# A change to a kernel

A Trainium2 kernel in Tile for eight cores. Each change is traced through the code before it is run; then its result is given, and at the end why.

## The inputs

From the reference program:

~~~python
kernel_name = 'mk_recurrent_d1_jaxref_r4_f7f2bd'
_drawn_inputs = setup_float32
def setup_float32(seed: int=0):
    np.random.seed(seed)
    _w = jnp.asarray
    def _L0_attn_setup():
        import jax, jax.numpy as jnp
        import numpy as np
        B, S, HMODEL = (2, 1024, 512)
        NH, HD, K = (16, 128, 4)
        RMS_EPS = 1e-05
        L2_EPS = 1e-06
        def causal_conv_silu(x, w):
            Kw = w.shape[1]
            xp = jnp.pad(x, ((0, 0), (Kw - 1, 0), (0, 0)))
            out = sum((w[:, i] * xp[:, i:i + x.shape[1], :] for i in range(Kw)))
            return jax.nn.silu(out)
        def l2norm(x):
            return x * jax.lax.rsqrt(jnp.sum(x * x, axis=-1, keepdims=True) + L2_EPS)
        key = jax.random.key(0)
        ks = jax.random.split(key, 10)
        def p(k, shape, std=0.02):
            return jax.random.normal(k, shape, jnp.float32) * std
        return {'x': jax.random.normal(ks[0], (B, S, HMODEL), jnp.float32), 'Wq': p(ks[1], (NH * HD, HMODEL)), 'Wk': p(ks[2], (NH * HD, HMODEL)), 'Wv': p(ks[3], (NH * HD, HMODEL)), 'Wb': p(ks[4], (NH, HMODEL)), 'Wo': p(ks[5], (HMODEL, NH * HD)), 'conv_q': p(ks[6], (NH * HD, K), 0.3), 'conv_k': p(ks[7], (NH * HD, K), 0.3), 'conv_v': p(ks[8], (NH * HD, K), 0.3), 'rms_w': jnp.ones((HD,), jnp.float32)}
    _L0_attn_in = _L0_attn_setup()
    def _L0_ffn_setup():
        import jax, jax.numpy as jnp
        import numpy as np
        DIM_IN = 512
        DIM_HIDDEN = 2048
        key = jax.random.key(0)
        k_x, k_g, k_u, k_d = jax.random.split(key, 4)
        s_in = 1.0 / np.sqrt(DIM_IN)
        s_hid = 1.0 / np.sqrt(DIM_HIDDEN)
        x = jax.random.normal(k_x, (4, 512, DIM_IN), dtype=jnp.float32)
        w_gate = jax.random.uniform(k_g, (DIM_HIDDEN, DIM_IN), jnp.float32, -s_in, s_in)
        w_up = jax.random.uniform(k_u, (DIM_HIDDEN, DIM_IN), jnp.float32, -s_in, s_in)
        w_down = jax.random.uniform(k_d, (DIM_IN, DIM_HIDDEN), jnp.float32, -s_hid, s_hid)
        return {'x': x, 'w_gate': w_gate, 'w_up': w_up, 'w_down': w_down}
    _L0_ffn_in = _L0_ffn_setup()
    _d = {'L0_attn_x': _L0_attn_in['x'], 'L0_attn_Wq': _L0_attn_in['Wq'], 'L0_attn_Wk': _L0_attn_in['Wk'], 'L0_attn_Wv': _L0_attn_in['Wv'], 'L0_attn_Wb': _L0_attn_in['Wb'], 'L0_attn_Wo': _L0_attn_in['Wo'], 'L0_attn_conv_q': _L0_attn_in['conv_q'], 'L0_attn_conv_k': _L0_attn_in['conv_k'], 'L0_attn_conv_v': _L0_attn_in['conv_v'], 'L0_attn_rms_w': _L0_attn_in['rms_w'], 'L0_ffn_w_gate': _L0_ffn_in['w_gate'], 'L0_ffn_w_up': _L0_ffn_in['w_up'], 'L0_ffn_w_down': _L0_ffn_in['w_down']}
    _x0 = _d['L0_attn_x']
    _d['L0_attn_x'] = jax.random.normal(jax.random.fold_in(jax.random.key(0), 1), (2, 1024, 512), dtype=_x0.dtype)
    del _x0
    return _d
def setup_float32(seed=0):
    import zlib
    import numpy as np
    out = dict(_drawn_inputs(seed))
    spreads = {'L0_attn_rms_w': (1.0, 0.6)}
    factors = {'L0_attn_Wb': 4.337}
    for name, (base, spread) in spreads.items():
        noise = np.random.default_rng([zlib.crc32(name.encode()), seed]).standard_normal(out[name].shape)
        drawn = base * np.exp(spread * noise) if base else spread * noise
        out[name] = jnp.asarray(drawn.astype(out[name].dtype))
    for name, factor in factors.items():
        out[name] = (out[name] * factor).astype(out[name].dtype)
    return out
def setup_inputs():
    return {k: jnp.asarray(v).astype(jnp.bfloat16) for k, v in setup_float32(0).items()}
~~~

## The kernel

This version passes the check below. Parts that the changes do not touch are left out, as marked.

~~~python
import numpy as np
import ml_dtypes
import concourse.tile as tile
import concourse.bass as bass
from concourse import mybir
from contextlib import ExitStack
BF = mybir.dt.bfloat16
F32 = mybir.dt.float32
A = mybir.ActivationFunctionType
OP = mybir.AluOpType
PSUM = bass.MemoryType.PSUM
DRAM = bass.MemoryType.DRAM
NH = 4
HALF = 512
GROUPS = [list(range(8))]
PIECES = [((0, 1, 2, 3), 64), ((4, 5), 32), ((6, 7), 32)]
def input_shard_spec():
    hs = ("core_b", "hbm")
    return {
        "L0_attn_Wq": (hs, None),
        "L0_attn_Wk": (hs, None),
        "L0_attn_Wv": (hs, None),
        "L0_attn_Wb": (hs, None),
        "L0_attn_conv_q": (hs, None),
        "L0_attn_conv_k": (hs, None),
        "L0_attn_conv_v": (hs, None),
    }
def _constants():
    p = np.arange(128)
    ident = np.eye(128, dtype=np.float32)
    id32 = (p[:, None] % 32 == np.arange(32)[None, :]).astype(np.float32)
    s, t = p[:, None], p[None, :]
    up = -(s < t).astype(np.float32)
    mt = (s <= t).astype(np.float32)
    gsel = (p[:, None] // 32 == np.arange(4)[None, :]).astype(np.float32)
    tt, ss = p[:, None] % 32, np.arange(32)[None, :]
    mk = [((((tt ^ ss) >> l) == 1) & (tt > ss)).astype(np.float32) for l in range(5)]
    return np.concatenate([ident, id32, up, mt, gsel] + mk, axis=1).astype(ml_dtypes.bfloat16)
class Buf:
    def __init__(self, pool):
        self.pool, self.users, self.slot = pool, [], None
class Task:
    def __init__(self, opts, fn, deps, bufs, lat):
        self.opts, self.fn, self.deps, self.bufs, self.lat = opts, fn, deps, bufs, lat
        self.succ, self.prio, self.start, self.end, self.eng = [], 0.0, None, None, None
class Plan:
    def __init__(self, pools, ready):
        self.tasks, self.pools, self.free = [], {k: [0.0] * n for k, n in pools.items()}, dict(ready)
    def add(self, opts, fn, deps=(), bufs=(), lat=0.0):
        t = Task(opts, fn, [d for d in deps if d is not None], list(bufs), lat)
        for d in t.deps:
            d.succ.append(t)
        for b in t.bufs:
            b.users.append(t)
        self.tasks.append(t)
        return t
    @staticmethod
    def edge(d, e):
        if d.eng == e and e == "T":
            return 0.0
        if d.lat:
            return d.lat
        return 0.2 if d.eng == "T" else 0.1
# ... lines 64 to 120 left out
def kernel(tc, ins, outs):
    E = mybir.EngineType
    with tc.manual_schedule(engines={E.PE, E.Activation, E.DVE, E.Pool, E.SP}):
        _body(tc, ins, outs)
def _body(tc, ins, outs):
    nc = tc.nc
    out = outs[0]
    V, S, G, PE = nc.vector, nc.scalar, nc.gpsimd, nc.tensor
    cb_np = _constants()
    cb_d = nc.inline_tensor(cb_np, name="cbt")
    with ExitStack() as ctx:
        P = ctx.enter_context(tc.tile_pool(name="persist", bufs=1))
        PD = ctx.enter_context(tc.tile_pool(name="bounce", bufs=1, space=DRAM))
        PP = ctx.enter_context(tc.tile_pool(name="banks", bufs=1, space=PSUM))
# ... lines 135 to 137 left out
        cb = P.tile([128, 580], BF, name="cb")
        S.dma_start(out=cb[:], in_=cb_d[:, :])
        ident, id32, upm, mtm, gsel = cb[:, 0:128], cb[:, 128:160], cb[:, 160:288], cb[:, 288:416], cb[:, 416:420]
        mk = [cb[:, 420 + 32 * l:452 + 32 * l] for l in range(5)]
        wT = P.tile([128, 3, 4, 512], BF, name="wT")
        WI = {"k": 0, "v": 1, "q": 2}
        AQ = P.tile([128, 32, 128], BF, name="AQ")
        xs = [AQ[:, 16 * h:16 * h + 16, :].rearrange("p (a b) c -> p a (b c)", a=4) for h in range(2)]
        cw = P.tile([128, 3, 4, 4], BF, name="cw")
        wb = P.tile([4, 512], BF, name="wb")
        rmsw_b = P.tile([128, 1], BF, name="rmsw_b")
        xo = P.tile([128, 2, 512], BF, name="xo")
        zc = P.tile([128, 6], BF, name="zc")
        V.memset(zc[:], 0.0)
        scr = [PD.tile([128, 2, 1027], BF, name=f"scr{j}") for j in range(4)]
        def load_x(h, t, n):
            nc.sync.dma_start(out=xs[h][:, t:t + n],
                              in_=xf[bass.ds(boff + h * HALF + t * 128, n * 128), :].rearrange("(t p) d -> p t d", p=128))
# ... lines 156 to 161 left out
        S.dma_start(out=wb[:], in_=ins["L0_attn_Wb"][:, :])
# ... lines 163 to 165 left out
        S.dma_start(out=rmsw_b[:], in_=ins["L0_attn_rms_w"].rearrange("(p o) -> p o", o=1))
# ... lines 167 to 173 left out
        wgT = P.tile([128, 4, 2048], BF, name="wgT")
        wuT = P.tile([128, 4, 2048], BF, name="wuT")
        wdT = P.tile([128, 16, 512], BF, name="wdT")
        woT = P.tile([128, 16, 512], BF, name="woT")
        ones = P.tile([128, 1], BF, name="ones")
        zeros = P.tile([128, 128], BF, name="zeros")
        G_half = P.tile([128, 16], F32, name="phalf")
        mhalf = P.tile([128, 4], F32, name="mhalf")
# ... lines 182 to 185 left out
        warm = P.tile([128, 1], BF, name="warm")
        S.activation(out=warm[:], in_=ones[:], func=A.Silu)
        xnT = P.tile([128, 4, 1024], BF, name="xnT")
        hT = xnT[:].rearrange("p a (b c) -> p (a b) c", c=256)
        xoT = P.tile([128, 4, 256], BF, name="xoT")
# ... lines 191 to 194 left out
        QT = P.tile([128, NH, 1024], BF, name="QT")
        Kh = P.tile([128, 8, NH, 128], BF, name="Kh")
        Vh = P.tile([128, 8, NH, 128], BF, name="Vh")
        epq = P.tile([128, 8, NH], F32, name="epq")
        sb = P.tile([128, 8, NH], F32, name="sb")
        be = P.tile([128, 8, NH], F32, name="be")
        th = P.tile([128, 8, NH], F32, name="th")
        ssk = P.tile([128, 8, NH], F32, name="ssk")
        se = P.tile([128, 8, NH], F32, name="se")
        rk = P.tile([128, 8, NH], F32, name="rk")
        so = P.tile([128, 8, NH], F32, name="so")
        s2 = P.tile([128, 8, NH], F32, name="s2")
        ro = P.tile([128, 8, NH], F32, name="ro")
        halo = P.tile([128, 4, 3], BF, name="halo")
        Wd = P.tile([128, NH, 4, 128], BF, name="Wd")
        Wst = P.tile([128, 32, 32], BF, name="Wst")
        wbT = P.tile([128, 4, 4], BF, name="wbT")
        rmsw = P.tile([128, 1], F32, name="rmsw")
        cwf = P.tile([128, 4, 4], F32, name="cwf")
        cwm = P.tile([128, 4, 8, 4], BF, name="cwm")
        cst = P.tile([128, 32], BF, name="cst")
        jk = P.tile([128, 128], BF, name="jk")
        jv = P.tile([128, 128], BF, name="jv")
        mv = P.tile([128, 10, 2], F32, name="mv")
        lst = P.tile([128, 10, 6], F32, name="lst")
        lve = P.tile([128, 10], F32, name="lve")
        lrs = P.tile([128, 10], F32, name="lrs")
        lnb = P.tile([128, 10], F32, name="lnb")
        shapes = {
            "pre": ([128, 4, 515], 2), "stk": ([128, 2, 4, HALF], 3), "kv": ([128, 4, 128], 3), "KT": ([128, 4, 128], 5),
            "xn": ([128, 512], 3), "AK": ([128, 8, 128], 2), "Tt": ([128, 8, 128], 3),
            "TL": ([64, 8, 64], 2), "Y6": ([128, 8, 64], 2), "Yc": ([128, 8, 32], 3), "Tc": ([128, 8, 32], 4),
            "TTc": ([128, 8, 32], 4), "WT": ([128, NH, 128], 3), "U": ([128, NH, 128], 3), "Sn": ([128, NH, 128], 3),
            "On": ([128, NH, 128], 2), "sg": ([128, 256], 2), "sgm": ([128, 512], 1),
        }
        slots = {k: [P.tile(sh, BF, name=f"{k}_{i}") for i in range(n)] for k, (sh, n) in shapes.items()}
        slots["ps"] = [PP.tile([128, 512], F32, name=f"bank{i}") for i in range(7)]
        Sp = PP.tile([128, NH, 128], F32, name="Sp")
        plan = Plan({k: len(v) for k, v in slots.items()}, {"T": 0.0, "A": 3.0, "V": 0.0, "P": 0.0, "D": 14.0, "X": 0.0})
        add = plan.add
        def B(b):
            return slots[b.pool][b.slot]
        def F(b, *shape):
            v = B(b)[:]
            return v if not shape else v.rearrange("p (a b) -> p a b", a=shape[0])
        def H(b, n):
            return B(b)[:].bitcast(BF)[:, 0:512].rearrange("p (a b) -> p a b", a=n)
        def copy(e, dst, src, scale=None):
            if e == "A":
                S.activation(out=dst, in_=src, func=A.Copy, scale=1.0 if scale is None else scale)
            elif scale is None:
                (V if e == "V" else G).tensor_copy(out=dst, in_=src)
            else:
                V.tensor_scalar(out=dst, in0=src, scalar1=scale, scalar2=None, op0=OP.mult)
        EV = {"A": 0.5, "V": 0.62}
        EH = {"A": 0.29, "V": 0.35}
        EB = {"V": 0.35, "A": 0.5}
        def at(t):
            k = add({"X": 0.0}, lambda e: None, lat=t)
            return k
        def load(o, i):
            return add({"D": 1.85}, lambda e: nc.sync.dma_start_transpose(out=o, in_=i), lat=2.0)
        zer = []
        for k, eng in (("Tt", {"P": 0.9, "V": 0.6}), ("TL", {"P": 0.4})):
            zer.append([add(eng, lambda e, s=s: (V if e == "V" else G).memset(s[:], 0.0)) for s in slots[k]])
        cbl, cwl, wbl = at(3.5), at(4.5), at(5.0)
        def f_wb(b):
            for kc in range(4):
                PE.transpose(B(b)[:].bitcast(BF)[:, kc * 4:kc * 4 + 4], wb[:, kc * 128:(kc + 1) * 128], cb[0:4, 0:4])
        b = Buf("ps")
        t = add({"T": 0.4}, lambda e, b=b: f_wb(b), [wbl, cbl], [b])
        wbT_t = add({"V": 0.1}, lambda e, b=b: V.tensor_copy(out=wbT[:].rearrange("p a b -> p (a b)"), in_=B(b)[:].bitcast(BF)[:, 0:16]), [t], [b])
        rmsw_t = add({"V": 0.1}, lambda e: V.tensor_copy(out=rmsw[:], in_=rmsw_b[:]), [at(8.0)])
        t = add({"V": 0.1}, lambda e: V.tensor_copy(out=cwf[:], in_=cw[:, 1]), [cwl])
        Wd_t = []
        for h in range(NH):
            def f_wd(e, h=h):
                for k in range(4):
                    (V if e == "V" else G).tensor_scalar(out=Wd[:, h, k, :], in0=ident, scalar1=cwf[:, h, k:k + 1], scalar2=None, op0=OP.mult)
            Wd_t.append(add({"V": 0.66, "P": 2.3}, f_wd, [t, cbl]))
        def f_cwm(e):
            for k in range(4):
                for jj, j in enumerate((0, 2)):
                    V.tensor_tensor(out=cwm[:, k, 4 * jj:4 * jj + 4], in0=cw[:, j, :, k].unsqueeze(2).to_broadcast([128, 4, 4]),
                                    in1=gsel.unsqueeze(1).to_broadcast([128, 4, 4]), op=OP.mult)
        t = add({"V": 0.8}, f_cwm, [cwl, cbl])
        b = Buf("ps")
        def f_pc(b):
            for k in range(4):
                PE.matmul(B(b)[32 * k:32 * k + 32, 0:32], lhsT=id32, rhs=cwm[:, k].rearrange("p a b -> p (a b)"), start=True, stop=True)
        t = add({"T": 0.2}, lambda e, b=b: f_pc(b), [t], [b])
        t = add({"V": 0.12}, lambda e, b=b: V.tensor_copy(out=cst[:], in_=B(b)[:, 0:32]), [t], [b])
        Wst_t = add({"V": 1.2, "P": 2.5}, lambda e: (V if e == "V" else G).tensor_tensor(
            out=Wst[:], in0=id32.unsqueeze(1).to_broadcast([128, 32, 32]),
            in1=cst[:].unsqueeze(2).to_broadcast([128, 32, 32]), op=OP.mult), [t])
        def ln(src, i, ld, dst):
            def f_st(e):
                V.bn_stats(out=lst[:, i, :], in_=src)
                V.bn_aggr(out=mv[:, i, :], in_=lst[:, i, :])
                V.tensor_scalar(out=lve[:, i:i + 1], in0=mv[:, i, 1:2], scalar1=1e-5, scalar2=None, op0=OP.add)
            t1 = add({"V": 0.8}, f_st, [ld])
            t2 = add({"P": 0.35}, lambda e: G.tensor_tensor(out=lrs[:, i:i + 1], in0=lve[:, i:i + 1], in1=mhalf[:, 0:1], op=OP.pow), [t1])
            t3 = add({"V": 0.07}, lambda e: V.scalar_tensor_tensor(out=lnb[:, i:i + 1], in0=mv[:, i, 0:1], scalar=-1.0,
                                                                  in1=lrs[:, i:i + 1], op0=OP.mult, op1=OP.mult), [t2])
            xb = Buf("xn")
            def f_xn(e):
                if e == "V":
                    V.tensor_scalar(out=B(xb)[:], in0=src, scalar1=lrs[:, i:i + 1], scalar2=lnb[:, i:i + 1], op0=OP.mult, op1=OP.add)
                else:
                    S.activation(out=B(xb)[:], in_=src, func=A.Identity, scale=lrs[:, i:i + 1], bias=lnb[:, i:i + 1])
            t4 = add({"V": 0.3, "A": 0.85}, f_xn, [t3], [xb])
            pb = Buf("ps")
            def f_tr(e):
                for kc in range(4):
                    PE.transpose(H(pb, 4)[:, kc, :], B(xb)[:, kc * 128:(kc + 1) * 128], ident)
            t5 = add({"T": 0.35}, f_tr, [t4, cbl], [xb, pb])
            return add(EB, lambda e: copy(e, dst, H(pb, 4)), [t5], [pb])
        ldx = [at(4.0), at(4.5), at(5.0), at(5.5)] + [at(8.6)] * 4
        xT = [ln(xs[c // 4][:, c % 4], c, ldx[c], xnT[:, :, c * 128:(c + 1) * 128]) for c in range(8)]
        ldo = at(16.0)
        oT = [ln(xo[:, i], 8 + i, ldo, xoT[:, :, i * 128:(i + 1) * 128]) for i in range(2)]
        ldw = {"k": at(6.8), "v": at(10.5), "q": at(12.5)}
        sb_t = []
        for hf in range(2):
            b = Buf("ps")
            def f_pb(e, b=b, hf=hf):
                for i in range(4):
                    c = 4 * hf + i
                    for kc in range(4):
                        PE.matmul(B(b)[:, i * 4:i * 4 + 4], lhsT=xnT[:, kc, c * 128:(c + 1) * 128], rhs=wbT[:, kc, :],
                                  start=(kc == 0), stop=(kc == 3))
            t = add({"T": 0.45}, f_pb, xT[4 * hf:4 * hf + 4] + [wbT_t], [b])
            pbt = t
            sl = slice(4 * hf, 4 * hf + 4)
            t = add({"A": 0.2}, lambda e, b=b, sl=sl: S.activation(out=th[:, sl].rearrange("p a b -> p (a b)"), in_=B(b)[:, 0:16],
                                                                  func=A.Tanh, scale=0.5), [t], [b])
            t = add({"V": 0.07}, lambda e, sl=sl: V.tensor_scalar(out=be[:, sl], in0=th[:, sl], scalar1=0.5, scalar2=0.5, op0=OP.mult, op1=OP.add), [t])
            for u in range(2):
                s_ = slice(4 * hf + 2 * u, 4 * hf + 2 * u + 2)
                sb_t += [add({"P": 1.55}, lambda e, s_=s_: G.tensor_tensor(out=sb[:, s_].rearrange("p a b -> p (a b)"),
                                                                          in0=be[:, s_].rearrange("p a b -> p (a b)"),
                                                                          in1=G_half[:, 0:8], op=OP.pow), [t])] * 2
        xnT_readers = [pbt]
        def project(n, hf):
            pre = Buf("pre")
            res = []
            for h in range(NH):
                b = Buf("ps")
                def f_pr(e, b=b, h=h):
                    for kc in range(4):
                        PE.matmul(B(b)[:], lhsT=wT[:, WI[n], kc, h * 128:(h + 1) * 128], rhs=xnT[:, kc, hf * HALF:(hf + 1) * HALF],
                                  start=(kc == 0), stop=(kc == 3))
                t = add({"T": 1.0}, f_pr, xT[4 * hf:4 * hf + 4] + [ldw[n]], [b, pre])
                xnT_readers.append(t)
                res.append(add(EV, lambda e, b=b, h=h: copy(e, B(pre)[:, h, 3:515], B(b)[:]), [t], [b, pre]))
            return pre, res
        halo_t = add({"V": 0.07}, lambda e: V.memset(halo[:], 0.0))
        Kh_t, KT_b, KT_t, AK_b, AK_t = [], [], [], [], []
        def keys(hf):
            nonlocal halo_t
            pre, res = project("k", hf)
            hd = add({"V": 0.08}, lambda e: V.tensor_copy(out=B(pre)[:, :, 0:3], in_=halo[:]), [halo_t], [pre])
            if hf == 0:
                halo_t = add({"V": 0.08}, lambda e: V.tensor_copy(out=halo[:], in_=B(pre)[:, :, 512:515]), res + [hd], [pre])
            for i in range(4):
                c = 4 * hf + i
                if c % 2 == 0:
                    AK_b.append(Buf("AK"))
                b, kb = Buf("ps"), Buf("kv")
                def f_cv(e, b=b, i=i):
                    for h in range(NH):
                        for k in range(4):
                            PE.matmul(F(b, 4)[:, h, :], lhsT=B(pre)[:, h, i * 128 + k:i * 128 + k + 128], rhs=Wd[:, h, k, :],
                                      start=(k == 0), stop=(k == 3))
                t = add({"T": 1.0}, f_cv, res + [hd] + Wd_t, [b, pre, kb])
                t = add({"A": 0.5}, lambda e, b=b, kb=kb: S.activation(out=B(kb)[:], in_=F(b, 4), func=A.Silu), [t], [b, kb])
                def f_ss(e, kb=kb, c=c):
                    for h in range(NH):
                        V.scalar_tensor_tensor(out=jv[:], in0=B(kb)[:, h, :], scalar=1.0, in1=B(kb)[:, h, :], op0=OP.mult,
                                               op1=OP.mult, accum_out=ssk[:, c, h:h + 1])
                    V.tensor_scalar(out=se[:, c, :], in0=ssk[:, c, :], scalar1=1e-6, scalar2=None, op0=OP.add)
                t = add({"V": 0.95}, f_ss, [t], [kb])
                t = add({"P": 0.95}, lambda e, c=c: G.tensor_tensor(out=rk[:, c, :], in0=se[:, c, :], in1=mhalf[:], op=OP.pow), [t])
                def f_kh(e, kb=kb, c=c):
                    for h in range(NH):
                        V.tensor_scalar(out=Kh[:, c, h, :], in0=B(kb)[:, h, :], scalar1=rk[:, c, h:h + 1], scalar2=sb[:, c, h:h + 1],
                                        op0=OP.mult, op1=OP.mult)
                t = add({"V": 0.7}, f_kh, [t, sb_t[c]], [kb])
                Kh_t.append(t)
                b, kt = Buf("ps"), Buf("KT")
                def f_kt(e, b=b, c=c):
                    for h in range(NH):
                        PE.transpose(H(b, 4)[:, h, :], Kh[:, c, h, :], ident)
                t = add({"T": 0.28}, f_kt, [t], [b, kt])
                t = add(EB, lambda e, b=b, kt=kt: copy(e, B(kt)[:], H(b, 4)), [t], [b, kt])
                KT_b.append(kt)
                KT_t.append(t)
                b = Buf("ps")
                def f_kk(e, b=b, kt=kt):
                    for h in range(NH):
                        PE.matmul(F(b, 4)[:, h, :], lhsT=B(kt)[:, h, :], rhs=B(kt)[:, h, :], start=True, stop=True)
                ak = AK_b[-1]
                t = add({"T": 0.28}, f_kk, [t], [b, kt, ak])
                AK_t.append(add({"V": 0.62}, lambda e, b=b, ak=ak, c=c: V.tensor_tensor(
                    out=B(ak)[:, 4 * (c % 2):4 * (c % 2) + 4, :], in0=F(b, 4), in1=upm.unsqueeze(1).to_broadcast([128, NH, 128]),
                    op=OP.mult), [t], [b, ak]))
        def stacked(n, hf):
            pre, res = project(n, hf)
            got = []
            for hp in range(2):
                D = scr[2 * "vq".index(n) + hp]
# ... lines 406 to 412 left out
                    def f_rd(e, st=st, D=D, g=g):
                        base = D[32 * g:32 * g + 32, :, hf * HALF:hf * HALF + HALF]
                        nc.sync.dma_start(out=B(st)[:, :, g, :],
                                          in_=bass.AP(base.tensor, base.offset, [[1, 4], [2 * 1027, 32], [1027, 2], [1, HALF]]))
# ... lines 417 to 422 left out
        epq_t = [[] for _ in range(2)]
        def values(hf):
            for hp, (st, rd) in enumerate(stacked("v", hf)):
                for u in range(2):
                    b, kb = Buf("ps"), Buf("kv")
                    def f_cv(e, b=b, st=st, u=u, hp=hp):
                        for cc in range(2):
                            for h in range(2):
                                for g in range(4):
                                    i = 2 * u + cc
                                    PE.matmul(F(b, 4)[:, 2 * cc + h, 32 * g:32 * g + 32], lhsT=B(st)[:, h, g, i * 128:i * 128 + 128],
                                              rhs=Wst[:, 16 + (2 * hp + h) * 4 + g, :], start=True, stop=True)
                    t = add({"T": 0.5}, f_cv, rd + [Wst_t], [b, st, kb])
                    t = add({"A": 0.5}, lambda e, b=b, kb=kb: S.activation(out=B(kb)[:], in_=F(b, 4), func=A.Silu), [t], [b, kb])
                    def f_vh(e, kb=kb, u=u, hp=hp):
                        for cc in range(2):
                            c = 4 * hf + 2 * u + cc
                            for h in range(2):
                                (V if e == "V" else G).tensor_scalar(out=Vh[:, c, 2 * hp + h, :], in0=B(kb)[:, 2 * cc + h, :],
                                                                     scalar1=sb[:, c, 2 * hp + h:2 * hp + h + 1], scalar2=None, op0=OP.mult)
                    t = add({"V": 0.7, "P": 2.35}, f_vh, [t, sb_t[4 * hf + 2 * u]], [kb])
                    for cc in range(2):
                        Vh_t[4 * hf + 2 * u + cc].append(t)
        def queries(hf):
            for hp, (st, rd) in enumerate(stacked("q", hf)):
                for hh in range(2):
                    h = 2 * hp + hh
                    b, qb, b2 = Buf("ps"), Buf("xn"), Buf("ps")
                    def f_cv(e, b=b, st=st, h=h, hh=hh):
                        for g in range(4):
                            PE.matmul(B(b)[32 * g:32 * g + 32, :], lhsT=Wst[:, h * 4 + g, :], rhs=B(st)[:, hh, g, :], start=True, stop=True)
# ... lines 454 to 457 left out
                    t = add({"V": 0.36, "P": 1.15}, lambda e, qb=qb, q_=q_: (V if e == "V" else G).tensor_tensor(
                        out=B(qb)[:], in0=q_, in1=q_, op=OP.mult), [t], [qb])
                    def f_qs(e, qb=qb, b2=b2):
                        for i in range(4):
                            PE.matmul(B(b2)[:, i:i + 1], lhsT=B(qb)[:, i * 128:(i + 1) * 128], rhs=ones[:], start=True, stop=True)
                    t = add({"T": 0.15}, f_qs, [t], [qb, b2])
                    epq_t[hf].append(add({"V": 0.1}, lambda e, b2=b2, h=h: V.tensor_scalar(
                        out=epq[:, 4 * hf:4 * hf + 4, h], in0=B(b2)[:, 0:4], scalar1=1e-6, scalar2=128e-5, op0=OP.add, op1=OP.mult), [t], [b2]))
        AQ_t = [None] * 8
        def gramq(c):
            b = Buf("ps")
            def f_kq(e):
                for h in range(NH):
                    PE.matmul(F(b, 4)[:, h, :], lhsT=B(KT_b[c])[:, h, :], rhs=QT[:, h, c * 128:c * 128 + 128], start=True, stop=True)
            t = add({"T": 0.28}, f_kq, [KT_t[c]] + QT_t[c // 4], [b, KT_b[c]])
            AQ_t[c] = add({"V": 0.62}, lambda e: V.tensor_tensor(out=AQ[:, 4 * c:4 * c + 4, :], in0=F(b, 4),
                                                                in1=mtm.unsqueeze(1).to_broadcast([128, NH, 128]), op=OP.mult), [t] + xT, [b])
        Tt_b, Tt_t = [], []
        blk = lambda t, i, q: t[32 * i:32 * i + 32, q, :]
        def inverse(g):
            ak, tt, tl, acc = AK_b[g], Buf("Tt"), Buf("TL"), Buf("ps")
            na = lambda i, q, j: B(ak)[32 * i:32 * i + 32, q, 32 * j:32 * j + 32]
            X = lambda: F(acc, 16)
            t0 = add({"T": 0.25}, lambda e: PE.matmul(X(), lhsT=ident, rhs=id32.unsqueeze(1).to_broadcast([128, 16, 32]), start=True, stop=True,
                                                      skip_group_check=True), [cbl] + AK_t[2 * g:2 * g + 2], [acc, tt, tl])
            c_b = t_b = None
            tc_t = tt_t = None
            for l in range(5):
                yb, yc, nc_b, nt_b = Buf("ps"), Buf("Yc"), Buf("Tc"), Buf("TTc")
                def f_y(e, yb=yb, c_b=c_b):
                    y = F(yb, 16)
                    for q in range(8):
                        for i in range(4):
                            PE.matmul(blk(y, i, q), lhsT=na(i, q, i), rhs=id32[32 * i:32 * i + 32, :] if c_b is None else blk(B(c_b), i, q),
                                      start=True, stop=True)
                t = add({"T": 0.28}, f_y, AK_t[2 * g:2 * g + 2] + [tc_t], [yb, yc, ak] + ([c_b] if c_b else []))
                t = add({"V": 0.35}, lambda e, yb=yb, yc=yc, l=l: V.tensor_tensor(
                    out=B(yc)[:], in0=F(yb, 16)[:, 0:8], in1=mk[l].unsqueeze(1).to_broadcast([128, 8, 32]), op=OP.mult), [t], [yb, yc])
                def f_x(e, yc=yc, t_b=t_b):
                    for q in range(8):
                        for i in range(4):
                            r = id32[32 * i:32 * i + 32, :] if t_b is None else blk(B(t_b), i, q)
                            PE.matmul(blk(X(), i, q), lhsT=r, rhs=blk(B(yc), i, q), start=False, stop=True, skip_group_check=True)
                        for i in range(4):
                            r = id32[32 * i:32 * i + 32, :] if t_b is None else blk(B(t_b), i, q)
                            PE.matmul(blk(X(), i, 8 + q), lhsT=blk(B(yc), i, q), rhs=r, start=False, stop=True, skip_group_check=True)
                t = add({"T": 0.55}, f_x, [t, tt_t, t0], [yc, acc, nc_b, nt_b] + ([t_b] if t_b else []))
                tc_t = add(EH, lambda e, n=nc_b: copy(e, B(n)[:], X()[:, 0:8]), [t], [acc, nc_b])
                tt_t = add(EH, lambda e, n=nt_b: copy(e, B(n)[:], X()[:, 8:16]), [t], [acc, nt_b])
                c_b, t_b = nc_b, nt_b
            def f_d(e, t_b=t_b):
                for i in range(4):
                    copy(e, B(tt)[32 * i:32 * i + 32, :, 32 * i:32 * i + 32], B(t_b)[32 * i:32 * i + 32])
            def f_l(e, c_b=c_b):
                for i in range(2):
                    copy(e, B(tl)[32 * i:32 * i + 32, :, 32 * i:32 * i + 32], B(c_b)[32 * i:32 * i + 32])
            d1 = add({"P": 1.2, "V": 0.6}, f_d, [tt_t] + zer[0], [tt, t_b])
            d2 = add({"P": 0.6, "V": 0.3}, f_l, [tc_t] + zer[1], [tl, c_b])
            yb, yc, xb = Buf("ps"), Buf("Yc"), Buf("ps")
            def f_y2(e, c_b=c_b):
                for q in range(8):
                    for i in (0, 2):
                        PE.matmul(blk(F(yb, 16), i + 1, q), lhsT=na(i, q, i + 1), rhs=blk(B(c_b), i, q), start=True, stop=True,
                                  tile_position=(32 * i, 32 * i + 32))
            t = add({"T": 0.28}, f_y2, [tc_t], [yb, yc, ak, c_b])
            e1 = add(EH, lambda e: copy(e, B(yc)[32:64], F(yb, 16)[32:64, 0:8]), [t], [yb, yc])
            e2 = add(EH, lambda e: copy(e, B(yc)[96:128], F(yb, 16)[96:128, 0:8]), [t], [yb, yc])
            def f_x2(e, t_b=t_b):
                for q in range(8):
                    PE.matmul(blk(F(xb, 16), 1, q), lhsT=blk(B(t_b), 1, q), rhs=blk(B(yc), 1, q), start=True, stop=True)
                    for i in (1, 3):
                        PE.matmul(blk(F(xb, 16), i - 1, q), lhsT=blk(B(yc), i, q), rhs=blk(B(t_b), i, q), start=True, stop=True,
                                  tile_position=(32 * i, 32 * i - 32))
# ... lines 531 to 535 left out
            def f_y6(e):
                for q in range(8):
                    PE.matmul(F(b1, 8)[64:128, q, :], lhsT=B(ak)[0:64, q, 64:128], rhs=B(tl)[0:64, q, :], start=True, stop=True,
                              tile_position=(0, 64))
            t = add({"T": 0.4}, f_y6, [a1, d2], [b1, y6, ak, tl])
            t = add(EV, lambda e: copy(e, B(y6)[64:128], F(b1, 8)[64:128]), [t], [b1, y6])
            def f_x6(e):
                for q in range(8):
                    PE.matmul(F(b2, 8)[0:64, q, :], lhsT=B(y6)[64:128, q, :], rhs=B(tt)[64:128, q, 64:128], start=True, stop=True,
                              tile_position=(64, 0))
# ... lines 546 to 554 left out
        late = {}
        def scan(c):
# ... lines 557 to 560 left out
            if Sb is not None:
                wp, W = Buf("ps"), Buf("WT")
                def f_w(e):
                    for h in range(NH):
                        PE.matmul(F(wp, 4)[:, h, :], lhsT=Kh[:, c, h, :], rhs=B(tt)[:, o + h, :], start=True, stop=True)
# ... lines 566 to 568 left out
            for p in range(2):
                hs = (2 * p, 2 * p + 1)
                sl = slice(2 * p, 2 * p + 2)
                def f_u(e, hs=hs):
                    for h in hs:
                        PE.matmul(F(pu, 4)[:, h, :], lhsT=B(tt)[:, o + h, :], rhs=Vh[:, c, h, :], start=True, stop=(Sb is None))
                        if Sb is not None:
                            PE.matmul(F(pu, 4)[:, h, :], lhsT=B(W)[:, h, :], rhs=B(Sb)[:, h, :], start=False, stop=True)
# ... lines 577 to 580 left out
                if c < 7:
                    def f_s(e, hs=hs):
                        for h in hs:
                            PE.matmul(Sp[:, h, :], lhsT=Kh[:, c, h, :], rhs=B(U)[:, h, :], start=False, stop=True, skip_group_check=True)
                    t = add({"T": 0.15}, f_s, [t, sp0, St[p]], [U, Sn])
                    nt[p] = add(EH, lambda e, sl=sl: copy(e, B(Sn)[:, sl], Sp[:, sl]), [t], [Sn])
            st["S"], st["t"] = (Sn, nt) if c < 7 else (None, None)
            po, On = Buf("ps"), Buf("On")
            def f_o(e):
                for h in range(NH):
                    if Sb is not None:
                        PE.matmul(F(po, 4)[:, h, :], lhsT=QT[:, h, c * 128:(c + 1) * 128], rhs=B(Sb)[:, h, :], start=True, stop=False)
                    PE.matmul(F(po, 4)[:, h, :], lhsT=AQ[:, 4 * c + h, :], rhs=B(U)[:, h, :], start=(Sb is None), stop=True)
            t = add({"T": 0.55}, f_o, ut + [AQ_t[c]] + (St if Sb else []) + QT_t[c // 4], [po, On, U] + ([Sb] if Sb else []))
            sq_t = []
            for p in range(2):
                def f_sq(e, p=p):
                    for h in (2 * p, 2 * p + 1):
                        S.activation(out=jk[:], in_=F(po, 4)[:, h, :], func=A.Square, accum_out=so[:, c, h:h + 1])
                sq_t.append(add({"A": 0.52}, f_sq, [t], [po]))
            t = add({"V": 0.07}, lambda e: V.scalar_tensor_tensor(out=s2[:, c, :], in0=so[:, c, :], scalar=1.0 / 128, in1=epq[:, c, :],
                                                                 op0=OP.mult, op1=OP.add), sq_t + epq_t[c // 4])
            t = add({"P": 0.95}, lambda e: G.tensor_tensor(out=ro[:, c, :], in0=s2[:, c, :], in1=mhalf[:], op=OP.pow), [t])
            on_t = []
            for p in range(2):
                def f_on(e, p=p):
                    for h in (2 * p, 2 * p + 1):
                        copy(e, B(On)[:, h, :], F(po, 4)[:, h, :], ro[:, c, h:h + 1])
                on_t.append(add({"A": 0.52, "V": 0.54}, f_on, [t], [po, On]))
            pt = Buf("ps")
            def f_ot(e):
                for h in range(NH):
                    PE.transpose(H(pt, 4)[:, h, :], B(On)[:, h, :], ident)
            t = add({"T": 0.28}, f_ot, on_t, [pt, On])
            e_ = [i for i, (cs, _) in enumerate(PIECES) if c in cs][0]
            rows = PIECES[e_][1]
            ns, ci = 128 // rows, c - PIECES[e_][0][0]
            def f_sn(e):
                copy(e, snd(e_)[:, ns * ci:ns * ci + ns].rearrange("p s h t -> p h s t"),
                     H(pt, 4).rearrange("p h (s t) -> p h s t", s=ns), rmsw[:, 0:1])
            snd_t[c] = add({"V": 0.42, "A": 0.62}, f_sn, [t, rmsw_t] + late["projs"], [pt] + ([late["sndb"]] if e_ else []))
        def part(b, e_):
            return B(b)[:].rearrange("p a b -> p (a b)")[:, 1024 * (e_ - 1):1024 * e_].rearrange("p (s h t) -> p s h t", s=8, h=4)
        def snd(e_):
            return snd0 if e_ == 0 else part(late["sndb"], e_)
        def rcv(e_):
            return rcv0 if e_ == 0 else part(late["rcvb"], e_)
        gt_t = []
        def ffn():
            hts = []
            for m in range(16):
                b, sg = Buf("ps"), Buf("sg")
                ts = []
                for u, w in enumerate((wgT, wuT)):
                    def f_g(e, u=u, w=w, b=b, m=m):
                        for kc in range(4):
                            PE.matmul(F(b, 2)[:, u, :], lhsT=w[:, kc, m * 128:(m + 1) * 128], rhs=xoT[:, kc, :],
                                      start=(kc == 0), stop=(kc == 3))
                    ts.append(add({"T": 0.52}, f_g, oT + [late["w"][("g", "u")[u], m // 4]], [b]))
                t = add({"A": 0.29}, lambda e, b=b, sg=sg: S.activation(out=B(sg)[:], in_=F(b, 2)[:, 0, :], func=A.Silu), [ts[0]], [b, sg])
                hts.append(add({"V": 0.36}, lambda e, b=b, sg=sg, m=m: V.tensor_tensor(out=hT[:, m, :], in0=F(b, 2)[:, 1, :], in1=B(sg)[:], op=OP.mult),
                               [t, ts[1]] + xnT_readers, [b, sg]))
            for i in range(2):
                b = Buf("ps")
                t = None
                for p in range(4):
                    def f_d(e, b=b, p=p, i=i):
                        for m in range(4 * p, 4 * p + 4):
                            PE.matmul(B(b)[:], lhsT=hT[:, m, i * 128:(i + 1) * 128], rhs=wdT[:, m, :], start=(m == 0), stop=(m == 15))
                    t = add({"T": 1.0}, f_d, hts[4 * p:4 * p + 4] + [late["w"]["d", p], t], [b])
                gt_t.append(add({"A": 0.5}, lambda e, b=b, i=i: S.activation(out=gt[:, i, :], in_=B(b)[:], func=A.Silu), [t] + late["projs"], [b]))
        def tail(e_):
            cs, rows = PIECES[e_]
            ft, p0 = min(e_, 1), (64 if e_ == 2 else 0)
            pr = slice(p0, p0 + 2 * rows)
            ygb = late["yg"][ft]
            sb_, rb_ = ([], []) if e_ == 0 else ([late["sndb"]], [late["rcvb"]])
            def f_x(e):
                with tc.collective(replica_groups=GROUPS, shared_outs=[rcv(e_)], sems=1) as cc:
                    (sem,) = cc.sems
                    inc = cc.remote_dma_broadcast_einops(rcv(e_).rearrange("p r h t -> p r (h t)"), snd(e_).rearrange("p s h t -> p s (h t)"),
                                                         remote_sem=sem, rearrange="R p S f -> S p R f")
                    cc.wait_inc(sem, inc, acquire=[rcv(e_)])
            x = add({"P": 0.7}, f_x, [snd_t[c] for c in cs] + list(late["w"].values()) + late["projs"] + [late.get("coll")], sb_ + rb_, lat=3.2)
            b = Buf("ps")
            t = None
            for p in range(4):
                def f_w(e, p=p):
                    for k in range(4 * p, 4 * p + 4):
                        for a in range(2):
                            c0 = p0 + a * rows
                            PE.matmul(B(b)[c0:c0 + rows, :], lhsT=rcv(e_)[:, 4 * a + k // 4, k % 4, :], rhs=woT[:, k, :],
                                      start=(k == 0), stop=(k == 15), tile_position=(0, c0), skip_group_check=True)
                t = add({"T": 1.0}, f_w, [x, t], [b] + rb_)
            sg = Buf("sgm")
            t = add({"V": 0.62}, lambda e: V.tensor_tensor(out=B(sg)[pr], in0=B(b)[pr], in1=gt[pr, ft, :], op=OP.mult), [t, gt_t[ft]], [b, sg])
            t = add({"V": 0.36}, lambda e: V.tensor_tensor(out=ym[ft][pr], in0=B(sg)[pr], in1=xo[pr, ft, :], op=OP.add), [t], [sg])
            def yg():
                return B(ygb)[:].rearrange("p a b c -> p (a b c)").rearrange("p (r d) -> p r d", r=8)
            def f_g(e):
                with tc.collective(replica_groups=GROUPS, shared_outs=[yg()[pr]], sems=1) as cc:
                    (sem,) = cc.sems
                    inc = cc.remote_dma_broadcast_einops(yg()[pr], ym[ft][pr], remote_sem=sem, repeat="R p f -> S p R f")
                    cc.wait_inc(sem, inc, acquire=[yg()[pr]])
            t = add({"P": 0.7}, f_g, [t], [ygb], lat=3.2)
            late["coll"] = x
            for a in range(2):
                add({"D": 0.8}, lambda e, a=a: nc.sync.dma_start(
                    out=out[a, cs[0] * 128:(cs[-1] + 1) * 128, :].rearrange("(r i) d -> i r d", r=8),
                    in_=yg()[p0 + a * rows:p0 + (a + 1) * rows]), [t], [ygb], lat=2.0)
# ... lines 691 to 722 left out
~~~

## The check

Each version is built for the chip and then run in the instruction-level simulator with its race detector on. The run must end, and the outputs must be finite and agree with the reference within bounds. A version can fail by a data race, a semaphore race, a deadlock, NaN or inf, wrong values, a read of memory that it has not written, or a refusal by the build. The simulator fills memory that was never written with NaN and refuses most reads of bytes that still belong to an earlier tile. Tile gives a tile its slot at its first write; tiles of one tag take their slots in the order in which the code first writes them, while other ready work may be reordered; a deadlock over slots is found when the kernel is built.

## Change 1, to the kernel above

~~~diff
--- before.py
+++ after.py
@@ -230,7 +230,7 @@
         slots = {k: [P.tile(sh, BF, name=f"{k}_{i}") for i in range(n)] for k, (sh, n) in shapes.items()}
         slots["ps"] = [PP.tile([128, 512], F32, name=f"bank{i}") for i in range(7)]
         Sp = PP.tile([128, NH, 128], F32, name="Sp")
-        plan = Plan({k: len(v) for k, v in slots.items()}, {"T": 0.0, "A": 3.0, "V": 0.0, "P": 0.0, "D": 14.0, "X": 0.0})
+        plan = Plan({k: len(v) for k, v in slots.items()}, {"T": 0.6, "A": 3.0, "V": 0.6, "P": 0.6, "D": 16.0, "X": 0.0})
         add = plan.add
         def B(b):
             return slots[b.pool][b.slot]
@@ -275,9 +275,9 @@
         def f_cwm(e):
             for k in range(4):
                 for jj, j in enumerate((0, 2)):
-                    V.tensor_tensor(out=cwm[:, k, 4 * jj:4 * jj + 4], in0=cw[:, j, :, k].unsqueeze(2).to_broadcast([128, 4, 4]),
+                    (V if e == "V" else G).tensor_tensor(out=cwm[:, k, 4 * jj:4 * jj + 4], in0=cw[:, j, :, k].unsqueeze(2).to_broadcast([128, 4, 4]),
                                     in1=gsel.unsqueeze(1).to_broadcast([128, 4, 4]), op=OP.mult)
-        t = add({"V": 0.8}, f_cwm, [cwl, cbl])
+        t = add({"V": 0.7, "P": 1.2}, f_cwm, [cwl, cbl])
         b = Buf("ps")
         def f_pc(b):
             for k in range(4):
@@ -291,9 +291,9 @@
             def f_st(e):
                 V.bn_stats(out=lst[:, i, :], in_=src)
                 V.bn_aggr(out=mv[:, i, :], in_=lst[:, i, :])
-                V.tensor_scalar(out=lve[:, i:i + 1], in0=mv[:, i, 1:2], scalar1=1e-5, scalar2=None, op0=OP.add)
-            t1 = add({"V": 0.8}, f_st, [ld])
-            t2 = add({"P": 0.35}, lambda e: G.tensor_tensor(out=lrs[:, i:i + 1], in0=lve[:, i:i + 1], in1=mhalf[:, 0:1], op=OP.pow), [t1])
+            t1 = add({"V": 0.9}, f_st, [ld])
+            t2 = add({"P": 0.51}, lambda e: G.tensor_scalar(out=lrs[:, i:i + 1], in0=mv[:, i, 1:2], scalar1=1e-5, scalar2=-0.5,
+                                                           op0=OP.add, op1=OP.pow), [t1])
             t3 = add({"V": 0.07}, lambda e: V.scalar_tensor_tensor(out=lnb[:, i:i + 1], in0=mv[:, i, 0:1], scalar=-1.0,
                                                                   in1=lrs[:, i:i + 1], op0=OP.mult, op1=OP.mult), [t2])
             xb = Buf("xn")
@@ -302,18 +302,18 @@
                     V.tensor_scalar(out=B(xb)[:], in0=src, scalar1=lrs[:, i:i + 1], scalar2=lnb[:, i:i + 1], op0=OP.mult, op1=OP.add)
                 else:
                     S.activation(out=B(xb)[:], in_=src, func=A.Identity, scale=lrs[:, i:i + 1], bias=lnb[:, i:i + 1])
-            t4 = add({"V": 0.3, "A": 0.85}, f_xn, [t3], [xb])
+            t4 = add({"V": 0.33, "A": 0.72}, f_xn, [t3], [xb])
             pb = Buf("ps")
             def f_tr(e):
                 for kc in range(4):
                     PE.transpose(H(pb, 4)[:, kc, :], B(xb)[:, kc * 128:(kc + 1) * 128], ident)
-            t5 = add({"T": 0.35}, f_tr, [t4, cbl], [xb, pb])
+            t5 = add({"T": 0.28 if i >= 4 else 0.43}, f_tr, [t4, cbl], [xb, pb])
             return add(EB, lambda e: copy(e, dst, H(pb, 4)), [t5], [pb])
         ldx = [at(4.0), at(4.5), at(5.0), at(5.5)] + [at(8.6)] * 4
         xT = [ln(xs[c // 4][:, c % 4], c, ldx[c], xnT[:, :, c * 128:(c + 1) * 128]) for c in range(8)]
         ldo = at(16.0)
         oT = [ln(xo[:, i], 8 + i, ldo, xoT[:, :, i * 128:(i + 1) * 128]) for i in range(2)]
-        ldw = {"k": at(6.8), "v": at(10.5), "q": at(12.5)}
+        ldw = {"k": at(6.8), "v": at(10.8), "q": at(12.8)}
         sb_t = []
         for hf in range(2):
             b = Buf("ps")
@@ -331,7 +331,7 @@
             t = add({"V": 0.07}, lambda e, sl=sl: V.tensor_scalar(out=be[:, sl], in0=th[:, sl], scalar1=0.5, scalar2=0.5, op0=OP.mult, op1=OP.add), [t])
             for u in range(2):
                 s_ = slice(4 * hf + 2 * u, 4 * hf + 2 * u + 2)
-                sb_t += [add({"P": 1.55}, lambda e, s_=s_: G.tensor_tensor(out=sb[:, s_].rearrange("p a b -> p (a b)"),
+                sb_t += [add({"P": 1.63}, lambda e, s_=s_: G.tensor_tensor(out=sb[:, s_].rearrange("p a b -> p (a b)"),
                                                                           in0=be[:, s_].rearrange("p a b -> p (a b)"),
                                                                           in1=G_half[:, 0:8], op=OP.pow), [t])] * 2
         xnT_readers = [pbt]
@@ -344,7 +344,7 @@
                     for kc in range(4):
                         PE.matmul(B(b)[:], lhsT=wT[:, WI[n], kc, h * 128:(h + 1) * 128], rhs=xnT[:, kc, hf * HALF:(hf + 1) * HALF],
                                   start=(kc == 0), stop=(kc == 3))
-                t = add({"T": 1.0}, f_pr, xT[4 * hf:4 * hf + 4] + [ldw[n]], [b, pre])
+                t = add({"T": 1.05}, f_pr, xT[4 * hf:4 * hf + 4] + [ldw[n]], [b, pre])
                 xnT_readers.append(t)
                 res.append(add(EV, lambda e, b=b, h=h: copy(e, B(pre)[:, h, 3:515], B(b)[:]), [t], [b, pre]))
             return pre, res
@@ -366,20 +366,25 @@
                         for k in range(4):
                             PE.matmul(F(b, 4)[:, h, :], lhsT=B(pre)[:, h, i * 128 + k:i * 128 + k + 128], rhs=Wd[:, h, k, :],
                                       start=(k == 0), stop=(k == 3))
-                t = add({"T": 1.0}, f_cv, res + [hd] + Wd_t, [b, pre, kb])
+                t = add({"T": 1.06}, f_cv, res + [hd] + Wd_t, [b, pre, kb])
                 t = add({"A": 0.5}, lambda e, b=b, kb=kb: S.activation(out=B(kb)[:], in_=F(b, 4), func=A.Silu), [t], [b, kb])
-                def f_ss(e, kb=kb, c=c):
-                    for h in range(NH):
-                        V.scalar_tensor_tensor(out=jv[:], in0=B(kb)[:, h, :], scalar=1.0, in1=B(kb)[:, h, :], op0=OP.mult,
-                                               op1=OP.mult, accum_out=ssk[:, c, h:h + 1])
-                    V.tensor_scalar(out=se[:, c, :], in0=ssk[:, c, :], scalar1=1e-6, scalar2=None, op0=OP.add)
-                t = add({"V": 0.95}, f_ss, [t], [kb])
-                t = add({"P": 0.95}, lambda e, c=c: G.tensor_tensor(out=rk[:, c, :], in0=se[:, c, :], in1=mhalf[:], op=OP.pow), [t])
+                ss = []
+                for p in range(2):
+                    def f_ss(e, kb=kb, c=c, p=p):
+                        for h in (2 * p, 2 * p + 1):
+                            if e == "V":
+                                V.scalar_tensor_tensor(out=jv[:], in0=B(kb)[:, h, :], scalar=1.0, in1=B(kb)[:, h, :], op0=OP.mult,
+                                                       op1=OP.mult, accum_out=ssk[:, c, h:h + 1])
+                            else:
+                                S.activation(out=jk[:], in_=B(kb)[:, h, :], func=A.Square, accum_out=ssk[:, c, h:h + 1])
+                    ss.append(add({"V": 0.67, "A": 0.62}, f_ss, [t], [kb]))
+                t = add({"P": 0.98}, lambda e, c=c: G.tensor_scalar(out=rk[:, c, :], in0=ssk[:, c, :], scalar1=1e-6, scalar2=-0.5,
+                                                                   op0=OP.add, op1=OP.pow), ss)
                 def f_kh(e, kb=kb, c=c):
                     for h in range(NH):
                         V.tensor_scalar(out=Kh[:, c, h, :], in0=B(kb)[:, h, :], scalar1=rk[:, c, h:h + 1], scalar2=sb[:, c, h:h + 1],
                                         op0=OP.mult, op1=OP.mult)
-                t = add({"V": 0.7}, f_kh, [t, sb_t[c]], [kb])
+                t = add({"V": 0.89}, f_kh, [t, sb_t[c]], [kb])
                 Kh_t.append(t)
                 b, kt = Buf("ps"), Buf("KT")
                 def f_kt(e, b=b, c=c):
@@ -478,7 +483,7 @@
             ak, tt, tl, acc = AK_b[g], Buf("Tt"), Buf("TL"), Buf("ps")
             na = lambda i, q, j: B(ak)[32 * i:32 * i + 32, q, 32 * j:32 * j + 32]
             X = lambda: F(acc, 16)
-            t0 = add({"T": 0.25}, lambda e: PE.matmul(X(), lhsT=ident, rhs=id32.unsqueeze(1).to_broadcast([128, 16, 32]), start=True, stop=True,
+            t0 = add({"T": 0.36}, lambda e: PE.matmul(X(), lhsT=ident, rhs=id32.unsqueeze(1).to_broadcast([128, 16, 32]), start=True, stop=True,
                                                       skip_group_check=True), [cbl] + AK_t[2 * g:2 * g + 2], [acc, tt, tl])
             c_b = t_b = None
             tc_t = tt_t = None
@@ -490,7 +495,7 @@
                         for i in range(4):
                             PE.matmul(blk(y, i, q), lhsT=na(i, q, i), rhs=id32[32 * i:32 * i + 32, :] if c_b is None else blk(B(c_b), i, q),
                                       start=True, stop=True)
-                t = add({"T": 0.28}, f_y, AK_t[2 * g:2 * g + 2] + [tc_t], [yb, yc, ak] + ([c_b] if c_b else []))
+                t = add({"T": 0.31}, f_y, AK_t[2 * g:2 * g + 2] + [tc_t], [yb, yc, ak] + ([c_b] if c_b else []))
                 t = add({"V": 0.35}, lambda e, yb=yb, yc=yc, l=l: V.tensor_tensor(
                     out=B(yc)[:], in0=F(yb, 16)[:, 0:8], in1=mk[l].unsqueeze(1).to_broadcast([128, 8, 32]), op=OP.mult), [t], [yb, yc])
                 def f_x(e, yc=yc, t_b=t_b):
@@ -501,7 +506,7 @@
                         for i in range(4):
                             r = id32[32 * i:32 * i + 32, :] if t_b is None else blk(B(t_b), i, q)
                             PE.matmul(blk(X(), i, 8 + q), lhsT=blk(B(yc), i, q), rhs=r, start=False, stop=True, skip_group_check=True)
-                t = add({"T": 0.55}, f_x, [t, tt_t, t0], [yc, acc, nc_b, nt_b] + ([t_b] if t_b else []))
+                t = add({"T": 0.5}, f_x, [t, tt_t, t0], [yc, acc, nc_b, nt_b] + ([t_b] if t_b else []))
                 tc_t = add(EH, lambda e, n=nc_b: copy(e, B(n)[:], X()[:, 0:8]), [t], [acc, nc_b])
                 tt_t = add(EH, lambda e, n=nt_b: copy(e, B(n)[:], X()[:, 8:16]), [t], [acc, nt_b])
                 c_b, t_b = nc_b, nt_b
@@ -597,10 +602,10 @@
                 def f_sq(e, p=p):
                     for h in (2 * p, 2 * p + 1):
                         S.activation(out=jk[:], in_=F(po, 4)[:, h, :], func=A.Square, accum_out=so[:, c, h:h + 1])
-                sq_t.append(add({"A": 0.52}, f_sq, [t], [po]))
+                sq_t.append(add({"A": 0.4}, f_sq, [t], [po]))
             t = add({"V": 0.07}, lambda e: V.scalar_tensor_tensor(out=s2[:, c, :], in0=so[:, c, :], scalar=1.0 / 128, in1=epq[:, c, :],
                                                                  op0=OP.mult, op1=OP.add), sq_t + epq_t[c // 4])
-            t = add({"P": 0.95}, lambda e: G.tensor_tensor(out=ro[:, c, :], in0=s2[:, c, :], in1=mhalf[:], op=OP.pow), [t])
+            t = add({"P": 0.98}, lambda e: G.tensor_tensor(out=ro[:, c, :], in0=s2[:, c, :], in1=mhalf[:], op=OP.pow), [t])
             on_t = []
             for p in range(2):
                 def f_on(e, p=p):
@@ -647,7 +652,7 @@
                     def f_d(e, b=b, p=p, i=i):
                         for m in range(4 * p, 4 * p + 4):
                             PE.matmul(B(b)[:], lhsT=hT[:, m, i * 128:(i + 1) * 128], rhs=wdT[:, m, :], start=(m == 0), stop=(m == 15))
-                    t = add({"T": 1.0}, f_d, hts[4 * p:4 * p + 4] + [late["w"]["d", p], t], [b])
+                    t = add({"T": 1.06}, f_d, hts[4 * p:4 * p + 4] + [late["w"]["d", p], t], [b])
                 gt_t.append(add({"A": 0.5}, lambda e, b=b, i=i: S.activation(out=gt[:, i, :], in_=B(b)[:], func=A.Silu), [t] + late["projs"], [b]))
         def tail(e_):
             cs, rows = PIECES[e_]
@@ -671,7 +676,7 @@
                             c0 = p0 + a * rows
                             PE.matmul(B(b)[c0:c0 + rows, :], lhsT=rcv(e_)[:, 4 * a + k // 4, k % 4, :], rhs=woT[:, k, :],
                                       start=(k == 0), stop=(k == 15), tile_position=(0, c0), skip_group_check=True)
-                t = add({"T": 1.0}, f_w, [x, t], [b] + rb_)
+                t = add({"T": 1.16}, f_w, [x, t], [b] + rb_)
             sg = Buf("sgm")
             t = add({"V": 0.62}, lambda e: V.tensor_tensor(out=B(sg)[pr], in0=B(b)[pr], in1=gt[pr, ft, :], op=OP.mult), [t, gt_t[ft]], [b, sg])
             t = add({"V": 0.36}, lambda e: V.tensor_tensor(out=ym[ft][pr], in0=B(sg)[pr], in1=xo[pr, ft, :], op=OP.add), [t], [sg])
~~~

### Trace

1. The hunks, in order.
- `Plan(...)` ready times: T, V and P 0.0 to 0.6, D 14.0 to 16.0. Planner numbers only.
- `f_cwm`: may run on V or Pool. Touches `cw`, `gsel` and `cwm`, all BF in SBUF.
- `ln`: `f_st` loses the `lve` add; `t2` becomes a Pool `tensor_scalar` add/pow from `mv` into `lrs`.
- `t4`, `t5`, `ldw`, `sb_t`, `f_pr` and `f_cv`: estimates only.
- `keys`: `f_ss` is split into two tasks, V or A. A writes `jk` and `ssk`. `se` is dropped, and `rk` comes from a Pool `tensor_scalar`. The `f_kh` estimate changes.
- `inverse` t0, `f_y`, `f_x`; `f_sq`, `ro`, `f_d`, `f_w`: estimates only.

2. Ready times and estimates. `Task` stores `opts` as engine-to-duration, and `bufs` take a slot through `B(b)`: `slots[b.pool][b.slot]`. Could a new order let an instruction run before its input is written? Each task names its producers in `deps`, and Tile derives semaphores from the accesses themselves in the order emitted. A changed order therefore moves waits but does not remove them. `at(t)` tasks run `lambda e: None`; they carry only a time, so moving `ldw["v"]` from 10.5 to 10.8 removes no real wait on the weight load. The planner's selection loop is left out, so whether it can get stuck over slots cannot be read off directly.

3. Can the new tasks raise slot pressure? Before, one `f_ss` task listed `[kb]`; now two list it. `kb` is taken by `f_cv`, whose list is `[b, pre, kb]`, and its last user is still `f_kh`. The `kv` pool has three slots. For c=0 the users are conv, Silu, ss p=0, ss p=1 and `f_kh`; for c=3 and c=7 they are the same. No new `Buf` is requested by either half, so no new hold-and-wait edge exists. `rk` has no `bufs`, as before. Only the timing of the release shifts.

4. `f_cwm` on Pool. Operands: `cw[:, j, :, k].unsqueeze(2).to_broadcast([128, 4, 4])`, `gsel.unsqueeze(1).to_broadcast([128, 4, 4])`, out `cwm[:, k, 4 * jj:4 * jj + 4]`. For k=0, jj=0, j=0 the output is rows 0:4 of eight; for k=3, jj=1, j=2 it is rows 4:8. All shapes are [128, 4, 4]. Everything is in SBUF, so the PSUM ban on Pool is not met. The same kind of product with broadcast inputs already appears for Pool in `Wst_t`, with 32 by 32. Every element is written on either engine: 4 k times 2 jj times 16 covers 128 columns. The reader `f_pc` depends on this task. The Pool instructions here write disjoint columns and read nothing a preceding one wrote, so the warning in the Trainium skill's GPSIMD page about consecutive Pool instructions is not touched.

5. `ln`. Now: `G.tensor_scalar(out=lrs[:, i:i + 1], in0=mv[:, i, 1:2], scalar1=1e-5, scalar2=-0.5, op0=OP.add, op1=OP.pow)`. Is the order of operations right? op0 first gives var + 1e-5, then op1 raises it to -0.5. Formerly `lve` held var + 1e-5 and `mhalf` was the exponent; the name and the replaced `rsqrt` role make it -0.5. The values agree. `mv[:, i, 1:2]` is written by `bn_aggr(out=mv[:, i, :])` in t1, which is in the deps of t2. For i=0, 4 and 9 the index stays below 10. `mv` is F32 in SBUF, and so is `lrs`.

6. Is a two-op `tensor_scalar` with pow legal on Pool? The printed code runs `G.tensor_scalar` with `mult` in `f_wd` and runs `OP.pow` on G in `tensor_tensor`. The combination of pow with an immediate in `tensor_scalar` on Pool is the one new form. The Trainium skill does not say whether it is accepted. Both halves exist separately, and nothing printed refuses it, so a small build risk stays.

7. Dropped names. `lve` was written in `f_st` and read only by t2; `se` was written in `f_ss` and read only by the `rk` task. Does any printed line still read them? None does. The tiles are still created, but a slot is given at a first write, and none comes. `mhalf` is still read by `ro`. No never-written read follows from these lines.

8. The split `f_ss`. Loop: p=0 handles h=0,1; p=1 handles h=2,3, with `p=p, kb=kb, c=c` bound as defaults, so the late call sees the right values. `ssk[:, c, h:h + 1]` is written once for each (c, h), c 0..7, h 0..3: all 32 columns. `rk` reads `ssk[:, c, :]` with deps `ss`, both halves, whichever engines they got. `add` copies the list, and a new `ss = []` is made for each i.

9. The A path. `S.activation(out=jk[:], in_=B(kb)[:, h, :], func=A.Square, accum_out=ssk[...])`. Shapes are [128, 128] for `jk` and the input, [128, 1] F32 for the sum. The form equals `f_sq`, which writes `so` the same way with one activation for each column, so overwrite against add does not differ from a use already exercised. The Trainium skill's page on the ScalarE activation tables says the accumulator output adds fp32 results along the free dim, so the bf16 rounding of `jk` does not enter the sum. V's version likewise accumulates through `accum_out`.

10. Is `jk` now contended? In the printed lines its writers are `f_sq` (options A only) and the A branch of `f_ss`; `jv` is written only on V. So `jk` is a same-engine write after write, tracked by Tile, and nobody printed reads it. Two halves on V and A write different columns of `ssk`; `rk` waits for both by Tile's own access records. No unordered pair results.

11. `rk` value. (ssk + 1e-6)^-0.5, the same as `se` then pow. `f_kh` reads `rk[:, c, h:h + 1]` and depends on it and on `sb_t[c]`; `sb_t` has eight entries, two for each u, so c=7 is in range.

12. PSUM accumulation under the changed order. `f_x` uses `start=False` into `acc`, with deps `[t, tt_t, t0]`, so the opening `start=True` matmul stays first in that bank, and `acc` is held as a Buf until its last user. `Sp` has its own bank, and `f_s` depends on `sp0` and the previous `St[p]`. The groups keep their order from deps rather than from times. Parts of `inverse`, `scan` and `solve` are left out and not judged.

13. Collectives. In `tail`, x depends on `late.get("coll")`, and buffers are declared through `shared_outs`; only the estimate of `f_w` changes. The plan is computed from constants, so every core gets the same order.

14. Weighing. No certain fault was found. The riskiest new access is the shared `jk`/`ssk` write from ScalarE beside VectorE, closed by the deps `ss` and by Tile's own access records, which track the writes of `jk` too. Residual risks are the Pool `tensor_scalar` pow form and a slot stall in the unseen planner under the new times. The forecast is that the version passes.

Verdict before the run: it passes the check (chance of passing: 86 in 100).

### Result

The version was refused by the build.

~~~text
AssertionError: tensor_scalar on nc.gpsimd: op0=add and op1=pow must each be one of bypass, add, subtract, mult, max, min, is_equal, is_gt, is_ge, is_le, is_lt, the Pool engine's TENSOR_SCALAR op set (neuron-cc: NCC_IXCG966 "Instruction engine check failed (Pool)"; a bit-vector op pair is a Vector-engine-only form there, NCC_IBIR766). not_equal and the bit-vector ops run on nc.vector.tensor_scalar; divide, pow, mod and abs_max on neither engine's tensor_scalar
~~~

## Trying a fix

Step 6 names the form refused: `G.tensor_scalar` with `op0=OP.add, op1=OP.pow`. It stands in `t2` of `ln` and in the `rk` task of `keys`; both need mending. Pool accepts `add` there, so add into `lve` or `se`, then raise by `mhalf` through the proven Pool `tensor_tensor`, relieving VectorE.

~~~diff
--- before.py
+++ after.py
@@ -293,6 +293,8 @@
                 V.bn_aggr(out=mv[:, i, :], in_=lst[:, i, :])
             t1 = add({"V": 0.9}, f_st, [ld])
-            t2 = add({"P": 0.51}, lambda e: G.tensor_scalar(out=lrs[:, i:i + 1], in0=mv[:, i, 1:2], scalar1=1e-5, scalar2=-0.5,
-                                                           op0=OP.add, op1=OP.pow), [t1])
+            def f_rs(e):
+                G.tensor_scalar(out=lve[:, i:i + 1], in0=mv[:, i, 1:2], scalar1=1e-5, scalar2=None, op0=OP.add)
+                G.tensor_tensor(out=lrs[:, i:i + 1], in0=lve[:, i:i + 1], in1=mhalf[:, 0:1], op=OP.pow)
+            t2 = add({"P": 0.51}, f_rs, [t1])
             t3 = add({"V": 0.07}, lambda e: V.scalar_tensor_tensor(out=lnb[:, i:i + 1], in0=mv[:, i, 0:1], scalar=-1.0,
                                                                   in1=lrs[:, i:i + 1], op0=OP.mult, op1=OP.mult), [t2])
@@ -379,6 +381,8 @@
                                 S.activation(out=jk[:], in_=B(kb)[:, h, :], func=A.Square, accum_out=ssk[:, c, h:h + 1])
                     ss.append(add({"V": 0.67, "A": 0.62}, f_ss, [t], [kb]))
-                t = add({"P": 0.98}, lambda e, c=c: G.tensor_scalar(out=rk[:, c, :], in0=ssk[:, c, :], scalar1=1e-6, scalar2=-0.5,
-                                                                   op0=OP.add, op1=OP.pow), ss)
+                def f_rk(e, c=c):
+                    G.tensor_scalar(out=se[:, c, :], in0=ssk[:, c, :], scalar1=1e-6, scalar2=None, op0=OP.add)
+                    G.tensor_tensor(out=rk[:, c, :], in0=se[:, c, :], in1=mhalf[:], op=OP.pow)
+                t = add({"P": 0.98}, f_rk, ss)
                 def f_kh(e, kb=kb, c=c):
                     for h in range(NH):
~~~

Both refused instructions are gone; no other printed `tensor_scalar` uses `pow`. The added Pool form, one scalar with `scalar2=None`, already appears in `f_wd`, and the `pow` form passed before the change. Tile orders the new write and read of `lve` and `se`, whose tiles already exist, so no space is added. What the refusal may have hidden is a slot stall or ordering fault under the new estimates, in the left-out planner; that risk is modest. Chance of passing: 87 in 100.

The patched version passed the check.

The run confirms that the refusal is gone and that `add` with `scalar2=None`, then `pow` in `tensor_tensor`, passes on Pool; the patched version was not run on a chip. The patch cures the fault at both sites and gives up only the fused instruction at each, keeping both adds off VectorE. The estimates 0.51 and 0.98 stay, though each now covers two instructions. No other printed place needs mending.

## Why change 1 failed

The rule comes from the message: both ops of a Pool `tensor_scalar` must be in its listed set. That set has add but not pow, and the message bars pow from VectorE's `tensor_scalar` as well, so changing the engine would not have helped. Before the change, the add ran alone in a `tensor_scalar` and each pow in a Pool `tensor_tensor`, which kept these lines legal.

On a chip. The build refuses this version, so no program exists and nothing reaches a chip.

The trace in hindsight. Step 6 reached the deciding place and misjudged it: it closed on "Both halves exist separately, and nothing printed refuses it", leaving only a small build risk. The two halves were `G.tensor_scalar` with `mult` and `OP.pow` in `G.tensor_tensor`; those are different instructions, and an op accepted by one says nothing of the other. The step also called pow with an immediate the one new form, but no printed line before the change ran `add` in a Pool `tensor_scalar` either; the message lists `add` as allowed.

The printed code gave a hint. The kernel before the change kept the add on `V.tensor_scalar`, stored it in `lve` and `se`, and passed the exponents as the tiles `mhalf` and `G_half`, with every printed pow a `tensor_tensor`. That detour hints that pow has no `tensor_scalar` form, though it does not prove it. Step 5 settled the arithmetic, the producer and the index range, and step 11 the value of `rk` and its reader; neither asked whether Pool takes the op. Step 14 then named the `jk`/`ssk` writes as the riskiest access, which the patched version keeps unchanged and passes with, and its forecast of a pass was false. Step 7's note that `lve` and `se` lose their writers holds for change 1; the patch gives them writers again, on Pool.

To carry over. When a change puts an op into a `tensor_scalar` or moves one to another engine, check both of its ops against that instruction's own set on that engine: on Pool, pow passes in `tensor_tensor`, while `tensor_scalar` refuses it on Pool and on VectorE.
